# Ordering of the weight-gram, weight-norm and router-score work that shares PSUM bank 7 between TensorE and VectorE

A Trainium2 kernel in raw Bass, reviewed for correctness before it was run.

## The reference

~~~python
import numpy as np
import jax
import jax.numpy as jnp
def _softmax(x, axis=-1):
    return jax.nn.softmax(x, axis=axis)
def _gelu(x):
    return jax.nn.gelu(x, approximate=True)
def _silu(x):
    return jax.nn.silu(x)
def _sigmoid(x):
    return jax.nn.sigmoid(x)
def _layernorm(x, axis=-1, eps=1e-05):
    m = jnp.mean(x, axis=axis, keepdims=True)
    v = jnp.var(x, axis=axis, keepdims=True)
    return (x - m) / jnp.sqrt(v + eps)
def _scatter_add(tgt, idx, src, axis=0):
    return tgt.at[idx].add(src)
def _segment_sum(src, seg, n):
    return jax.ops.segment_sum(src, seg, n)
kernel_name = 'mk_xattn_ffn_d1_seqx_r4_f4103c'
def setup_inputs(seed: int=0):
    np.random.seed(seed)
    _w = jnp.asarray
    def _rec_inputs():
        import jax
        import jax.numpy as jnp
        _rk = jax.random.key(seed)
        x = -7.109e-05 + 0.9999 * jax.random.normal(jax.random.fold_in(_rk, 1), (4, 512, 512), jnp.float32)
        _lenS = 512 - jax.random.randint(jax.random.fold_in(_rk, 7), (4,), 0, max(1, 512 // 4) + 1, jnp.int32)
        _lenS2 = 512 - jax.random.randint(jax.random.fold_in(_rk, 8), (4,), 0, max(1, 512 // 4) + 1, jnp.int32)
        _ctx_512P = jax.random.normal(jax.random.fold_in(_rk, 11), (4, 16, 128), jnp.float32)
        _ctx_512c = jax.random.dirichlet(jax.random.fold_in(_rk, 511), 0.3 * jnp.ones((16,), jnp.float32), (4, 512))
        _ctx_512t = jnp.einsum('bsk,bkd->bsd', _ctx_512c, _ctx_512P)
        _ctx_512t = _ctx_512t * jax.lax.rsqrt(jnp.mean(jnp.square(_ctx_512t)) + 1e-12) * 0.953939
        ctx_512 = 2.81802e-05 + 1.00001 * (_ctx_512t + 0.3 * jax.random.normal(jax.random.fold_in(_rk, 611), (4, 512, 128), jnp.float32))
        return (x, ctx_512)
    x, ctx_512 = _rec_inputs()
    def _L0_xattn_setup():
        import jax, jax.numpy as jnp
        import numpy as np
        EPS = 1e-06
        IMAGE_DIMS = 512
        key = jax.random.key(seed)
        k1, k2, k3 = jax.random.split(key, 3)
        B, I, J, D = (16, 512, 512, 128)
        p = jax.random.normal(k1, (B, I, J), dtype=jnp.float32)
        k_v = jax.random.normal(k2, (B, J, D), dtype=jnp.float32)
        W_k = jax.random.normal(k3, (D, D), dtype=jnp.float32) * (1.0 / np.sqrt(D))
        b_k = jnp.zeros((D,), dtype=jnp.float32)
        ln_gamma = jnp.ones((J,), dtype=jnp.float32)
        ln_beta = jnp.zeros((J,), dtype=jnp.float32)
        return {'p': p, 'k_v': k_v, 'W_k': W_k, 'b_k': b_k, 'ln_gamma': ln_gamma, 'ln_beta': ln_beta}
    _L0_xattn_all = _L0_xattn_setup()
    _L0_xattn_in = {k: v for k, v in _L0_xattn_all.items() if k in ('W_k', 'b_k', 'ln_gamma', 'ln_beta')}
    del _L0_xattn_all
    def _L0_ffn_setup():
        import jax, jax.numpy as jnp
        import numpy as np
        TOP_K = 2
        key = jax.random.key(seed)
        ks = jax.random.split(key, 5)
        B, T, D, E, H = (4, 512, 512, 8, 352)
        s = 1.0 / np.sqrt(D)
        sh = 1.0 / np.sqrt(H)
        return {'x': jax.random.normal(ks[0], (B, T, D), dtype=jnp.float32), 'Wg': jax.random.normal(ks[1], (E, D), dtype=jnp.float32) * s, 'W1': jax.random.normal(ks[2], (E, H, D), dtype=jnp.float32) * s, 'W2': jax.random.normal(ks[3], (E, H, D), dtype=jnp.float32) * s, 'W3': jax.random.normal(ks[4], (E, D, H), dtype=jnp.float32) * sh}
    _L0_ffn_all = _L0_ffn_setup()
    _L0_ffn_in = {k: v for k, v in _L0_ffn_all.items() if k in ('Wg', 'W1', 'W2', 'W3')}
    del _L0_ffn_all
    return {'x': x, 'ctx_512': ctx_512, 'L0_xattn_W_k': _L0_xattn_in['W_k'], 'L0_xattn_b_k': _L0_xattn_in['b_k'], 'L0_xattn_ln_gamma': _L0_xattn_in['ln_gamma'], 'L0_xattn_ln_beta': _L0_xattn_in['ln_beta'], 'L0_ffn_Wg': _L0_ffn_in['Wg'], 'L0_ffn_W1': _L0_ffn_in['W1'], 'L0_ffn_W2': _L0_ffn_in['W2'], 'L0_ffn_W3': _L0_ffn_in['W3']}
def reference(x, ctx_512, L0_xattn_W_k, L0_xattn_b_k, L0_xattn_ln_gamma, L0_xattn_ln_beta, L0_ffn_Wg, L0_ffn_W1, L0_ffn_W2, L0_ffn_W3):
    import jax
    import jax.numpy as jnp
    def _L0_xattn_ref(p, k_v, W_k, b_k, ln_gamma, ln_beta):
        import jax, jax.numpy as jnp
        import numpy as np
        EPS = 1e-06
        IMAGE_DIMS = 512
        kv = k_v @ W_k.T + b_k
        out = jnp.einsum('bij,bjd->bid', p, kv)
        scale = IMAGE_DIMS ** (-0.5)
        sim = jnp.einsum('bid,bjd->bij', out, kv) * scale
        mu = jnp.mean(sim, axis=-1, keepdims=True)
        var = jnp.var(sim, axis=-1, keepdims=True)
        sim = (sim - mu) * jax.lax.rsqrt(var + EPS) * ln_gamma + ln_beta
        attn = jax.nn.softmax(sim, axis=-1)
        return attn
    def _L0_ffn_ref(x, Wg, W1, W2, W3):
        import jax, jax.numpy as jnp
        import numpy as np
        TOP_K = 2
        E = Wg.shape[0]
        scores = jnp.einsum('btd,ed->bte', x, Wg)
        topk_s, topk_i = jax.lax.top_k(scores, TOP_K)
        probs = jax.nn.softmax(topk_s, axis=-1)
        onehot = (topk_i[..., None] == jnp.arange(E)).astype(x.dtype)
        w = jnp.einsum('btk,btke->bte', probs, onehot)
        y = jnp.zeros_like(x)
        for e in range(E):
            h = jax.nn.silu(jnp.einsum('btd,hd->bth', x, W1[e])) * jnp.einsum('btd,hd->bth', x, W2[e])
            y = y + w[..., e:e + 1] * jnp.einsum('bth,dh->btd', h, W3[e])
        return y
    x = x + _L0_xattn_ref(_layernorm(x, axis=-1), ctx_512, L0_xattn_W_k, L0_xattn_b_k, L0_xattn_ln_gamma, L0_xattn_ln_beta)
    x = x + _L0_ffn_ref(_layernorm(x, axis=-1), L0_ffn_Wg, L0_ffn_W1, L0_ffn_W2, L0_ffn_W3)
    return x
_drawn_inputs = setup_inputs
def setup_inputs(seed=0):
    import zlib
    import numpy as np
    out = dict(_drawn_inputs(seed))
    spreads = {'L0_xattn_b_k': (0.0, 2.0),
     'L0_xattn_ln_gamma': (1.0, 0.6),
     'L0_xattn_ln_beta': (0.0, 2.0)}
    factors = {'ctx_512': 2.93, 'L0_xattn_W_k': 5.095}
    for name, (base, spread) in spreads.items():
        noise = np.random.default_rng([zlib.crc32(name.encode()), seed]).standard_normal(out[name].shape)
        drawn = base * np.exp(spread * noise) if base else spread * noise
        out[name] = jnp.asarray(drawn.astype(out[name].dtype))
    for name, factor in factors.items():
        out[name] = (out[name] * factor).astype(out[name].dtype)
    return out
~~~

## The kernel before

This version failed with a data race:

~~~text
PsumBankConflict: PSUM bank conflict (core 0): DVE READ(bank7) and the earlier PE WRITE(bank7) both use PSUM bank 7, partitions 0-31, and nothing orders them: the earlier instruction is PE instruction #55 and engine DVE is only synchronized with PE instructions through #44. Two engines may not access one 2048-byte PSUM bank within the same 32-partition quadrant at the same time, reads included and whether or not their bytes overlap (here partitions 0-127 on PE and 0-127 on DVE): the bank is one single-ported RAM per partition and the hardware does not arbitrate. On trn2 the NEFF runs to completion and NRT reports TRAINIUM_NC_ERROR_TYPE_PSUM_COLLISION (NRT_EXEC_COMPLETED_WITH_ERR, code 1004), a colliding read can return corrupted data and a colliding Activation or DVE write is mostly dropped; measured for every pairing of a PE write, an Activation read or write and a DVE read or write in one block, clean across quadrants and across banks. Order the two with a semaphore wait, or put them on different banks. (neuron-cc's scheduler fences such pairs, in a pass concourse does not run; Tile serializes the accesses to each PSUM bank.)
Prior Instruction I-2569 :  PE Matmult out=[dt.float32@bank7_set+256:[[512, 128], [1, 128]]] in=[dt.bfloat16@W3_set+8193:[[24576, 128], [2, 128]], dt.bfloat16@W3_set+8193:[[24576, 128], [2, 128]]] start_tensor_calc=False stop_tensor_calc=True tile_size=(128, 128) tile_position=(0, 0)  update:S[s_wg]++1
[cut]
~~~

Parts that the change does not touch are left out, as marked.

~~~python
from contextlib import ExitStack
import numpy as np
import concourse.bass as bass
from concourse import mybir
ALU = mybir.AluOpType
ACT = mybir.ActivationFunctionType
F32, F16, BF16, I32, U32 = mybir.dt.float32, mybir.dt.float16, mybir.dt.bfloat16, mybir.dt.int32, mybir.dt.uint32
AX = mybir.AxisListType
P = 128
B, N, D = 4, 512, 512
C = 128
E, H = 8, 352
T = B * N
TPB = N // P
G = T // P
DC = D // P
HCH = [(0, 128), (128, 128), (256, 96)]
HC = len(HCH)
TOPK = 2
NT = (TOPK * T + E * (P - 1)) // P
NQ = NT + 1
ROW = D + 4
XEPS, SEPS = 1e-5, 1e-6
NTHR = T // P
W12N, W3N = DC * 2 * H, HC * D
WH = W12N // 2
RING = 4
WARM_GATHER = 28
NSCALE = 2.0 ** 10
WSCALE = 2.0 ** 15
# ... lines 31 to 34 left out
def build(nc, x, xT, ctxT, wkT, bk, gamma, beta, wgT, w12, w3, out):
    ctx = ExitStack()
    with ctx:
        def sb(name, shape, dt=F32):
            return ctx.enter_context(nc.sbuf_tensor(name, shape, dt))
        def sem(name):
            return ctx.enter_context(nc.semaphore(name))
        bank = [ctx.enter_context(nc.psum_tensor(f"bank{i}", [P, 512], F32)) for i in range(8)]
        n_table = nc.dram_tensor("n_table", [T, ROW], F32, kind="Internal").ap()
# ... lines 44 to 164 left out
        s_w3 = [sem(f"s_w3_{i}") for i in range(E)]
        s_wg, s_wq, s_wqp, s_wmax, s_wrs, s_wsc, s_wrec, s_winv = [
            sem(n) for n in ("s_wg", "s_wq", "s_wqp", "s_wmax", "s_wrs", "s_wsc", "s_wrec", "s_winv")]
        s_hi, s_lo = sem("s_hi"), sem("s_lo")
        s_w3q, s_w3qp, s_w3s, s_w3r, s_w3sc, s_w3rec, s_yinv, s_yt = [
# ... lines 170 to 180 left out
        s_bn, s_mv, s_va, s_al, s_S, s_T, s_L, s_E, s_ei, s_x1 = [
            sem(n) for n in ("s_bn", "s_mv", "s_va", "s_al", "s_S", "s_T", "s_L", "s_E", "s_ei", "s_x1")]
        s_xn, s_sq, s_vd, s_vr, s_rs, s_n, s_nTp, s_nT, s_scp, s_sc, s_top, s_ti = [
            sem(n) for n in ("s_xn", "s_sq", "s_vd", "s_vr", "s_rs", "s_n", "s_nTp", "s_nT", "s_scp", "s_sc", "s_top", "s_ti")]
        s_r = sem("s_r")
        s_oh, s_cntp, s_ohq, s_rq, s_ohr, s_tab, s_et = [
# ... lines 187 to 192 left out
        NCONST = 15
        def hold(eng, site, *waits):
# ... lines 195 to 198 left out
            if eng is nc.vector or eng.engine == nc.vector.engine:
                eng.memset(spare_v[:, site:site + 1], 0.0)
            else:
                eng.tensor_tensor(spare_p[0:1, site:site + 1], half[0:1, :], half[0:1, :], ALU.add)
        def lag(b, i, k):
# ... lines 204 to 206 left out
        def lead(b, i, k=1):
            return (b, i + k) if i + k < TPB else (b + 1, i + k - TPB)
        def real(b):
            return 0 <= b < B
# ... lines 211 to 222 left out
        FIRST, PAIRS = 3, (NT - 2 - 3) // 2
# ... lines 224 to 237 left out
        def _(eng):
# ... lines 239 to 253 left out
            def load_w3(e):
                first = min(E - 1, RING + (e * W3N + W3N - 1) // W12N)
                eng.wait_ge(s_lo, 2 * first + 2)
                eng.dma_start(W3[:, e * W3N:(e + 1) * W3N], w3[e]).then_inc(s_w3[e], 16)
# ... lines 258 to 393 left out
        def _(eng):
# ... lines 395 to 449 left out
                    eng.activation(edl[:, cols], dlt[:, cols], ACT.Exp).then_inc(s_ed, 1)
            def weights(n):
                k, h = n // 2 - 1, n % 2
                if 0 <= k < E:
                    eng.wait_ge(s_wsc, k + 1)
                    eng.activation(Wp[:, 2 * k * W12N + h * WH:2 * k * W12N + (h + 1) * WH], wst[k % RING][:, h * WH:(h + 1) * WH],
                                   ACT.Copy, scale=wscale[:, k:k + 1]).then_inc(s_hi, 1)
            eng.wait_ge(s_key, 16 * 3)
            kv_evac(0)
            kvj_evac(0)
            o_evac(0)
            batches(slot, None, weights)
            for e in range(E):
                eng.wait_ge(s_w3[e], 16)
                wait(eng, s_w3q, e)
                eng.activation(w3junk, W3[:, e * W3N:(e + 1) * W3N], ACT.Square, accum_out=w3sq[:, e:e + 1]).then_inc(s_w3q, 1)
            eng.activation(spare_a[:, 1:2], half[:, :], ACT.Silu)
            def mT_evac(j, r):
                t = 2 * j + r
                if exists(t):
                    eng.wait_ge(s_mTp, t + 1)
                    wait(eng, s_bp, t - 1)
                    eng.activation(nTm[r][:, 0:D], bank[5][:, :], ACT.Copy, scale=NSCALE).then_inc(s_mT, 1)
            def w3_high(t, r, e, c):
                if not exists(t):
                    return
                wait(eng, s_yp, t - 1)
                eng.activation(w3p[r][:, c * D:(c + 1) * D], W3[:, bass.ds(e * W3N + c * D, D)], ACT.Copy,
                               scale=w3sc[:, bass.ds(e, 1)]).then_inc(s_w3h, 1)
            def tile(j, r):
                t = 2 * j + r
                j1, r1 = j + (1 if r else 0), 1 - r
                e = None
                if exists(t):
                    e = eng.value_load(ecoli[0:1, bass.ds(t, 1)], min_val=0, max_val=E - 1)
                    eng.wait_ge(s_ap, t + 1)
                    wait(eng, s_h, t - 1)
                    eng.activation(act_a[r], bank[r][:, 0:H], ACT.Silu, scale=winv[:, bass.ds(e, 1)]).then_inc(s_a, 1)
                if exists(t - 1):
                    eng.wait_ge(s_hTp, t)
                    wait(eng, s_yp, t - 2)
                    eng.activation(hT[1 - r][:, 0, :], bank[6][:, 0:HC * P], ACT.Copy).then_inc(s_hT, 1)
                w3_high(t, r, e, 0)
                w3_high(t, r, e, 1)
                if not second(j1, r1):
                    mT_evac(j1, r1)
                w3_high(t, r, e, 2)
                if exists(t - 1):
                    eng.wait_ge(s_yp, t)
                    eng.wait_ge(s_wm, t)
                    wait(eng, s_sct, 16 * (t - 2))
                    eng.activation(ym[1 - r], bank[4 if r else 7][:, :], ACT.Copy, scale=wm[:, 1 - r:2 - r]).then_inc(s_y, 1)
            eng.wait_ge(s_et, 1)
            eng.wait_ge(s_tab, 1)
            eng.wait_ge(s_winv, 2 * E)
            mT_evac(0, 0)
            mT_evac(0, 1)
            eng.wait_ge(s_w3sc, 1)
            expert_tiles(eng, tile)
        @block.vector
        def _(eng):
            def centre_keys(b):
                eng.wait_ge(s_kv, b + 1)
                eng.tensor_scalar(kneg[:, :], ksum[:, :], -1.0 / N, None, ALU.mult).then_inc(s_kneg, 1)
                eng.wait_ge(s_kneg, b + 1)
                eng.tensor_scalar(kv_s[:, :], kv_s[:, :], kneg[:, 0:1], None, ALU.add).then_inc(s_kvc, 1)
            def gram_copy(b):
                eng.wait_ge(s_Gp, b + 1)
                wait(eng, s_ogp, b)
                eng.tensor_scalar(G_s[:, :], bank[0][:, 0:C], 1.0 / N, None, ALU.mult).then_inc(s_G, 1)
            def square_in(b):
                eng.wait_ge(s_ogp, b + 1)
                eng.wait_ge(s_o, b + 1)
                wait(eng, s_mp, b)
                eng.tensor_tensor(prod_s[:, :], bank[0][:, :], oT_s[:, :], ALU.mult).then_inc(s_prod, 1)
            def mean_square(b):
                eng.wait_ge(s_mp, b + 1)
                eng.tensor_scalar(msq[:, :], bank[1][:, 0:TPB], N * SEPS * XEPS, None, ALU.add).then_inc(s_msq, 1)
            def x_stats(b, i):
                g, k = g_of(b, i), i % 2
                eng.wait_ge(s_xl[i], 16 * (b + 1))
                eng.bn_stats(bn[:, k, :], x_s[:, i, :]).then_inc(s_bn, 1)
                hold(eng, 3, (s_bn, g + 1))
                eng.bn_aggr(mv[:, k, :], bn[:, k, :]).then_inc(s_mv, 1)
            def scale_in(b, i):
                g, k = g_of(b, i), i % 2
                eng.wait_ge(s_mv, g + 1)
                eng.wait_ge(s_msq, b + 1)
                wait(eng, s_al, g - 1)
                eng.tensor_scalar(va[:, k:k + 1], mv[:, k, 1:2], N * SEPS, msq[:, i:i + 1], ALU.mult, ALU.add).then_inc(s_va, 1)
            def router(b):
                cols = bass.ds(b * TPB, TPB)
                eng.wait_ge(s_ti, TPB * (b + 1) + 1)
                eng.tensor_tensor(dlt[:, cols], top[:, :, 1],
                                  top[:, :, 0], ALU.subtract).then_inc(s_dl, 1)
                eng.tensor_copy(wrow[:, cols, 2:4], topi[:, :, 0:2]).then_inc(s_wi, 1)
            def router_weights(b):
                cols = bass.ds(b * TPB, TPB)
                eng.wait_ge(s_ed, b + 1)
                eng.tensor_scalar(wden[:, cols], edl[:, cols], 1.0, None, ALU.add).then_inc(s_wd, 1)
                eng.wait_ge(s_wd, b + 1)
                w1 = wrow[:, cols, 0:1].rearrange("p g a -> p (g a)")
                w2 = wrow[:, cols, 1:2].rearrange("p g a -> p (g a)")
                eng.reciprocal(w1, wden[:, cols]).then_inc(s_w1, 1)
                eng.wait_ge(s_w1, b + 1)
                eng.tensor_tensor(w2, edl[:, cols], w1, ALU.mult).then_inc(s_w2, 1)
            def weight_squares(k):
                eng.wait_ge(s_wg, 2 * k + 2)
                wait(eng, s_wqp, k - 1)
                wait(eng, s_wq, k)
                eng.tensor_tensor_reduce(wjunk[:, :, :], bank[7][:, 2 * P:4 * P].rearrange("p (h m) -> p h m", m=P),
                                         ident[:, None, :].to_broadcast([P, 2, P]), 1.0, 0.0, ALU.mult, ALU.add,
                                         wsq[:, k % 2:k % 2 + 1]).then_inc(s_wq, 1)
            def weight_sums(k):
                eng.wait_ge(s_wqp, k + 1)
                wait(eng, s_wrs, k - 1)
                cols = slice(k % 2, k % 2 + 1)
                eng.tensor_tensor(wsum[:, cols], bank[7][:, E:E + 1], guard[:, 0:1], ALU.max).then_inc(s_wmax, 1)
            def weight_scale(k):
                eng.wait_ge(s_wrs, k + 1)
                r = wrs[:, k % 2:k % 2 + 1]
                eng.tensor_scalar(wscale[:, k:k + 1], r, WSCALE, None, ALU.mult).then_inc(s_wsc, 1)
                eng.tensor_scalar(winvh[:, k:k + 1], r, 2.0 ** 7 / (WSCALE * NSCALE), None, ALU.mult).then_inc(s_winv, 1)
                eng.reciprocal(wrec[:, k % 2:k % 2 + 1], r).then_inc(s_wrec, 1)
                eng.wait_ge(s_wrec, k + 1)
                eng.tensor_scalar(winv[:, k:k + 1], wrec[:, k % 2:k % 2 + 1], 1.0 / (WSCALE * NSCALE), None, ALU.mult).then_inc(s_winv, 1)
            def weights(n):
                if n % 2 == 1 and 0 <= (n - 1) // 2 < E:
                    weight_scale((n - 1) // 2)
                k, h = (n - 3) // 2, (n - 3) % 2
                if 0 <= k < E:
                    eng.wait_ge(s_hi, 2 * k + h + 1)
                    cols = slice(h * WH, (h + 1) * WH)
                    high = Wp[:, 2 * k * W12N:(2 * k + 1) * W12N]
                    low = Wp[:, (2 * k + 1) * W12N:(2 * k + 2) * W12N]
                    eng.scalar_tensor_tensor(low[:, cols], wst[k % RING][:, cols], wscale[:, k:k + 1], high[:, cols],
                                             ALU.mult, ALU.subtract).then_inc(s_lo, 1)
            def slot(b, i):
                if i == 3 and real(b + 1):
                    square_in(b + 1)
                bn_, in_ = lead(b, i)
                if real(bn_):
                    x_stats(bn_, in_)
                    if i < TPB - 1:
                        scale_in(bn_, in_)
                if real(b):
                    g, k = g_of(b, i), i % 2
                    hold(eng, 4, (s_T, g + 1), (s_E, g - 1))
                    eng.tensor_tensor_reduce(L_s[:, k, :], L_s[:, k, :], beta_s[:, :], 1.0, 3.0e38, ALU.add, ALU.min,
                                             lmin[:, k:k + 1]).then_inc(s_L, 1)
                b1, i1 = lag(b, i, 1)
                if real(b1):
                    g, k = g_of(b1, i1), i1 % 2
                    eng.wait_ge(s_E, g + 1)
                    eng.reciprocal(einv[:, k:k + 1], esum[:, k:k + 1]).then_inc(s_ei, 1)
                    eng.wait_ge(s_ei, g + 1)
                    wait(eng, s_stx[k], 16 * (b1 * TPB // 2 + i1 // 2))
                    wait(eng, s_sq, g - 1)
                    wait(eng, s_n, g - 1)
                    eng.scalar_tensor_tensor(x1_s[:, k, :], L_s[:, k, :], einv[:, k:k + 1], x_s[:, i1, :], ALU.mult, ALU.add,
                                             accum_out=xsum[:, k:k + 1]).then_inc(s_x1, 1)
                    eng.wait_ge(s_x1, g + 1)
                    eng.tensor_scalar(xneg[:, k:k + 1], xsum[:, k:k + 1], -1.0 / D, None, ALU.mult).then_inc(s_xn, 1)
                if i == TPB - 1 and real(bn_):
                    mean_square(bn_)
                    scale_in(bn_, in_)
                if i == 2 and real(b + 1):
                    gram_copy(b + 1)
                n = TPB * (b + 1) + i - (TPB - 1)
                weights(n)
                if i == 3 and real(b + 2):
                    centre_keys(b + 2)
                b3, i3 = lag(b, i, 3)
                if real(b3):
                    g = g_of(b3, i3)
                    eng.wait_ge(s_scp, g + 3)
                    eng.wait_ge(s_ti, g + 1)
                    eng.tensor_copy(sc[:, :], bank[7][:, 0:E]).then_inc(s_sc, 1)
                    hold(eng, 5, (s_sc, g + 2))
                    eng.max(top[:, i3, :], sc[:, :]).then_inc(s_top, 1)
                    hold(eng, 6, (s_top, g + 1))
                    eng.max_index(topi[:, i3, :], top[:, i3, :], sc[:, :]).then_inc(s_ti, 1)
                    if i3 == 3:
                        router(b3)
                        if b < B:
                            router_weights(b3)
                if n % 2 == 0 and 0 <= n // 2 < E:
                    weight_sums(n // 2)
                if n % 2 == 1 and 0 < n // 2 + 1 < E:
                    weight_squares(n // 2 + 1)
            eng.memset(spare_v[:, 12:13], 0.0).then_inc(s_scp, 1)
            eng.memset(spare_v[:, 13:14], 0.0).then_inc(s_scp, 1)
            eng.memset(spare_v[:, 14:15], 0.0).then_inc(s_sc, 1)
            eng.memset(spare_v[:, 15:16], 0.0).then_inc(s_ti, 1)
            centre_keys(0)
            eng.wait_ge(s_gam, 16 * 2)
            eng.tensor_scalar(gam_s[:, :], gam_s[:, :], -1.0, None, ALU.mult).then_inc(s_ngam, 1)
            eng.tensor_scalar(beta_s[:, :], beta_s[:, :], -1.0, None, ALU.mult).then_inc(s_ngam, 1)
            gram_copy(0)
            eng.wait_ge(s_const, NCONST)
            weight_squares(0)
            batches(slot)
            steps = [0]
            def then(ins):
                steps[0] += 1
                ins.then_inc(s_r, 1)
                eng.wait_ge(s_r, steps[0])
            eng.wait_ge(s_const, NCONST)
            eng.wait_ge(s_wi, B)
            eng.wait_ge(s_op, B)
            eng.tensor_tensor(oh[:, :, :, :], wrow[:, :, 2:4, None].to_broadcast([P, G, TOPK, E]),
                              iota[:, None, None, 0:E].to_broadcast([P, G, TOPK, E]), ALU.is_equal).then_inc(s_oh, 1)
            router_weights(B - 1)
            eng.wait_ge(s_cntp, 1)
            then(eng.tensor_reduce(cnt[:, :], bank[1][:, 0:G * TOPK * E].rearrange("p (c e) -> p e c", e=E), AX.X, ALU.add))
            then(eng.tensor_tensor(cmp_n[:, :, :], cnt[:, :, None].to_broadcast([P, E, NTHR]),
                                   thr[:, None, :].to_broadcast([P, E, NTHR]), ALU.is_gt))
            then(eng.tensor_reduce(ntile[:, :], cmp_n[:, :, :], AX.X, ALU.add))
            then(eng.tensor_tensor_scan(tend[:, :], ntile[:, :], zero8[:, :], 0.0, ALU.add, ALU.add))
            then(eng.tensor_tensor(start[:, :], tend[:, :], ntile[:, :], ALU.subtract))
            then(eng.tensor_scalar(start[:, :], start[:, :], float(P), None, ALU.mult))
            then(eng.tensor_tensor(base[:, :, :], bank[0][:, 0:G * E].rearrange("p (g e) -> p g e", e=E),
                                   start[:, None, :].to_broadcast([P, G, E]), ALU.add))
            then(eng.tensor_tensor(pick[:, :, :].rearrange("p (g k) e -> p g k e", k=TOPK), oh[:, :, :, :],
                                   base[:, :, None, :].to_broadcast([P, G, TOPK, E]), ALU.mult))
            then(eng.tensor_reduce(pos[:, :], pick[:, :, :], AX.X, ALU.add))
            then(eng.tensor_copy(posi[:, :], pos[:, :]))
            eng.tensor_scalar(ri[:, :], posi[:, :], P - 1, None, ALU.bitwise_and).then_inc(s_r, 1)
            eng.tensor_scalar(qi[:, :], posi[:, :], 7, None, ALU.arith_shift_right).then_inc(s_r, 1)
            steps[0] += 2
            eng.wait_ge(s_r, steps[0])
# ... lines 681 to 691 left out
            then(eng.tensor_reduce(ecol[:, :], cmp_t, AX.X, ALU.add))
            then(eng.tensor_scalar(ecol[:, :], ecol[:, :], float(E - 1), None, ALU.min))
            eng.tensor_copy(ecoli[:, :], ecol[:, :]).then_inc(s_et, 1)
            eng.wait_ge(s_tab, 1)
# ... lines 696 to 713 left out
                eng.scalar_tensor_tensor(w3p[r][:, W3N + c * D:W3N + (c + 1) * D], W3[:, bass.ds(e * W3N + c * D, D)],
                                         w3sc[:, bass.ds(e, 1)], w3p[r][:, c * D:(c + 1) * D], ALU.mult, ALU.subtract).then_inc(s_w3l, 1)
            def low_rows(j, r):
                t = 2 * j + r
                if not exists(t):
                    return
                eng.wait_ge(s_mT, t + 1)
                eng.scalar_tensor_tensor(nTm[r][:, D:2 * D], bank[5][:, :], NSCALE, nTm[r][:, 0:D], ALU.mult,
                                         ALU.subtract).then_inc(s_ml, 1)
            def tile(j, r):
                t = 2 * j + r
                e = None
                if exists(t):
                    e = eng.value_load(ecoli[0:1, bass.ds(t, 1)], min_val=0, max_val=E - 1)
                    eng.wait_ge(s_ng[r], 16 * (j + 1))
                    wait(eng, s_wm, t)
                    eng.tensor_scalar(wsel[:, :], ng[r][:, D + 2:D + 4], ecol[:, bass.ds(t, 1)], yinv[:, bass.ds(e, 1)],
                                      ALU.is_equal, ALU.mult).then_inc(s_ws, 1)
                    hold(eng, 7, (s_ws, t + 1), (s_y, t - 1))
                    eng.tensor_tensor_reduce(wmul[:, :], wsel[:, :], ng[r][:, D:D + 2], 1.0, 0.0, ALU.mult, ALU.add,
                                             wm[:, r:r + 1]).then_inc(s_wm, 1)
                if exists(t - 1):
                    eng.wait_ge(s_hT, t)
                    eng.tensor_tensor(hT[1 - r][:, 1, :], bank[6][:, 0:HC * P], hT[1 - r][:, 0, :], ALU.subtract).then_inc(s_hl, 1)
                w3_low(t, r, e, 0)
                if exists(t):
                    eng.wait_ge(s_a, t + 1)
                    eng.wait_ge(s_bp, t + 1)
                    wait(eng, s_hTp, t - 1)
                    eng.scalar_tensor_tensor(hid[r], bank[2 + r][:, 0:H], winvh[:, bass.ds(e, 1)], act_a[r], ALU.mult, ALU.mult).then_inc(s_h, 1)
                    if not second(j + (1 if r else 0), 1 - r):
                        low_rows(j + (1 if r else 0), 1 - r)
                w3_low(t, r, e, 1)
                w3_low(t, r, e, 2)
            eng.wait_ge(s_et, 1)
            low_rows(0, 0)
            low_rows(0, 1)
            w3_scale()
            eng.wait_ge(s_yinv, 1)
            expert_tiles(eng, tile)
        @block.tensor
        def _(eng):
            def warm(moving, times):
                for _ in range(times):
                    eng.matmul(bank[7][:, 0:moving.shape[-1]], ones16[:, :], moving, start=True, stop=True)
            def keys(b):
                wait(eng, s_prod, b)
                eng.matmul(bank[0][:, :], wk_s[:, :], ctx_s[:, bass.ds(b * N, N)], start=True, stop=True).then_inc(s_kvp, 1)
            def turn_keys(b):
                eng.wait_ge(s_kvc, b + 1)
                wait(eng, s_msq, b)
                for c in range(TPB):
                    mm = eng.transpose(bank[1][:, c * C:(c + 1) * C], kv_s[:, c * P:(c + 1) * P], ident[:, :])
                mm.then_inc(s_kvjp, 1)
            def gram(b):
                eng.wait_ge(s_kvj, b + 1)
                eng.wait_ge(s_kv, b + 1)
                for c in range(TPB):
                    mm = eng.matmul(bank[0][:, 0:C], kvj_s[:, c, :], kvj_s[:, c, :], start=(c == 0), stop=(c == TPB - 1))
                mm.then_inc(s_Gp, 1)
            def outs(b):
                eng.wait_ge(s_xT, 16 * (b + 1))
                eng.wait_ge(s_kvj, b + 1)
                for c in range(DC):
                    mm = eng.matmul(bank[1][:, :], kvj_s[:, c, :], xT_s[:, c * N:(c + 1) * N], start=(c == 0), stop=(c == DC - 1))
                mm.then_inc(s_op, 1)
            def gram_outs(b):
                eng.wait_ge(s_G, b + 1)
                eng.wait_ge(s_o, b + 1)
                eng.matmul(bank[0][:, :], G_s[:, :], oT_s[:, :], start=True, stop=True).then_inc(s_ogp, 1)
            def squares(b):
                eng.wait_ge(s_prod, b + 1)
                for i in range(TPB):
                    mm = eng.matmul(bank[1][:, i:i + 1], prod_s[:, i * P:(i + 1) * P], ones[:, 0:1], start=True, stop=True)
                mm.then_inc(s_mp, 1)
            def sims(b, i):
                g = g_of(b, i)
                eng.wait_ge(s_o, b + 1)
                eng.wait_ge(s_kvg, b + 1)
                wait(eng, s_T, g - TPB + 1)
                eng.matmul(bank[2 + i][:, :], oT_s[:, i * P:(i + 1) * P], kvg_s[:, :], start=True, stop=True).then_inc(s_S, 1)
            def turn_n(b, i):
                if real(b):
                    g, k = g_of(b, i), i % 2
                    eng.wait_ge(s_n, g + 1)
                    wait(eng, s_nT, g)
                    for c in range(DC):
                        mm = eng.transpose(bank[6][:, c * P:(c + 1) * P], n_s[:, k, c * P:(c + 1) * P], ident[:, :])
                    mm.then_inc(s_nTp, 1)
            def weight_norms(k, n):
                wait(eng, s_sc, n - 3 if n > 4 else 0)
                eng.wait_ge(s_wq, k + 1)
                eng.matmul(bank[7][:, E:E + 1], ones[:, :], wsq[:, k % 2:k % 2 + 1], start=True, stop=True).then_inc(s_wqp, 1)
            def weight_gram(k, h):
                eng.wait_ge(s_w[k % RING], 16 * (k // RING + 1))
                wait(eng, s_wq, k)
                pairs = wst[k % RING].bitcast(BF16).rearrange("p (n two) -> p n two", two=2)
                for c in range(h * WH // P, (h + 1) * WH // P):
                    cols = pairs[:, c * P:(c + 1) * P, 1]
                    mm = eng.matmul(bank[7][:, (2 + h) * P:(3 + h) * P], cols, cols, start=(c == h * WH // P),
                                    stop=(c == (h + 1) * WH // P - 1))
                mm.then_inc(s_wg, 1)
            def slot(b, i):
                draining = b >= B
                n = TPB * (b + 1) + i - (TPB - 1)
                if draining:
                    turn_n(*lag(b, i, 2))
                if i == 3 and real(b + 1):
                    squares(b + 1)
                if i == 1 and real(b + 1):
                    gram(b + 1)
                if n % 2 == 0 and 0 <= n // 2 < E:
                    weight_norms(n // 2, n)
                if n % 2 == 1 and 0 <= n // 2 < E:
                    eng.wait_ge(s_wmax, n // 2 + 1)
                b3, i3 = lag(b, i, 3)
                if real(b3):
                    g = g_of(b3, i3)
                    eng.wait_ge(s_nT, g + 1)
                    eng.wait_ge(s_sc, g + 1)
                    for c in range(DC):
                        mm = eng.matmul(bank[7][:, 0:E], nT_s[:, i3 % 2, c * P:(c + 1) * P], wg_s[:, c, :], start=(c == 0), stop=(c == DC - 1))
                    mm.then_inc(s_scp, 1)
                ba, ia = lead(b, i, 2)
                if real(ba) and i != 2:
                    sims(ba, ia)
                if not draining:
                    turn_n(*lag(b, i, 2))
                if i == 1 and real(b + 1):
                    outs(b + 1)
                if i == 2 and real(b + 1):
                    gram_outs(b + 1)
                    sims(ba, ia)
                if i == 3 and real(b + 2):
                    keys(b + 2)
                if i == 0 and real(b + 1):
                    turn_keys(b + 1)
                if n >= 0 and n // 2 + 1 < E:
                    weight_gram(n // 2 + 1, n % 2)
            eng.wait_ge(s_const, NCONST)
            eng.wait_ge(s_key, 16 * 3)
            keys(0)
            turn_keys(0)
            gram(0)
            outs(0)
            gram_outs(0)
            sims(0, 0)
            weight_gram(0, 0)
            weight_gram(0, 1)
            eng.wait_ge(s_cin, 16 * 2)
            batches(slot)
            eng.wait_ge(s_oh, 1)
            eng.matmul(bank[0][:, 0:G * E], below[:, :], oh[:, :, 0, :], start=True, stop=False)
            for s in range(1, G):
                for k in range(TOPK):
                    eng.matmul(bank[0][:, s * E:G * E], ones16[:, :], oh[:, 0:G - s, k, :], start=False,
                               stop=False, skip_group_check=True)
            eng.matmul(bank[0][:, 0:G * E], below[:, :], oh[:, :, 1, :], start=False, stop=True)
            eng.matmul(bank[1][:, 0:G * TOPK * E], ones16[:, :], oh[:, :, :, :].rearrange("p g k e -> p (g k e)"),
                       start=True, stop=True).then_inc(s_cntp, 1)
            eng.wait_ge(s_rq, 1)
            for c in range(G * TOPK):
                if c % G == 0:
                    eng.wait_ge(s_ohr, c // G + 1)
                mm = eng.matmul(bank[2][:, 0:NQ], oh_r[:, c, :], oh_q[:, c, :], start=(c == 0), stop=(c == G * TOPK - 1))
            mm.then_inc(s_tab, 1)
            warm(oh[:, :, :, :].rearrange("p g k e -> p (g k e)"), WARM_GATHER)
            def turn_rows(j, r):
                if not exists(2 * j + r):
                    return
                t = 2 * j + r
                eng.wait_ge(s_ng[r], 16 * (j + 1))
                wait(eng, s_mT, t)
                wait(eng, s_ml, t)
                for c in range(DC):
                    mm = eng.transpose(bank[5][:, c * P:(c + 1) * P], ng[r][:, c * P:(c + 1) * P], ident[:, :])
                mm.then_inc(s_mTp, 1)
            def up(e, which, r):
                for c in range(DC):
                    n_high, n_low = [nTm[r][:, k * D + c * P:k * D + (c + 1) * P] for k in range(2)]
                    w_high, w_low = [Wp[:, bass.ds(e * (2 * W12N) + (k * W12N + (2 * c + which) * H), H)] for k in range(2)]
                    for k, (n_, w_) in enumerate(((n_high, w_high), (n_high, w_low), (n_low, w_high))):
                        mm = eng.matmul(bank[2 * which + r][:, 0:H], n_, w_, start=(c == 0 and k == 0),
                                        stop=(c == DC - 1 and k == 2))
                return mm
            def tile(j, r):
                t = 2 * j + r
                if exists(t):
                    e = eng.value_load(ecoli[0:1, bass.ds(t, 1)], min_val=0, max_val=E - 1)
                    eng.wait_ge(s_ml, t + 1)
                    wait(eng, s_a, t - 1)
                    up(e, 0, r).then_inc(s_ap, 1)
                if exists(t - 1):
                    eng.wait_ge(s_h, t)
                    wait(eng, s_hl, t - 1)
                    for c, (h0, n) in enumerate(HCH):
                        mm = eng.transpose(bank[6][0:n, c * P:(c + 1) * P], hid[1 - r][:, h0:h0 + n], ident[:, :])
                    mm.then_inc(s_hTp, 1)
                if exists(t):
                    wait(eng, s_h, t - 1)
                    up(e, 1, r).then_inc(s_bp, 1)
                if not second(j + (1 if r else 0), 1 - r):
                    turn_rows(j + (1 if r else 0), 1 - r)
                if exists(t - 1):
                    eng.wait_ge(s_w3l, HC * t)
                    eng.wait_ge(s_hl, t)
                    wait(eng, s_y, t - 2)
                    for c, (h0, n) in enumerate(HCH):
                        h_high, h_low = [hT[1 - r][0:n, k, c * P:(c + 1) * P] for k in range(2)]
                        w_high, w_low = [w3p[1 - r][0:n, k * W3N + c * D:k * W3N + (c + 1) * D] for k in range(2)]
                        for k, (h_, w_) in enumerate(((h_high, w_high), (h_low, w_high), (h_high, w_low))):
                            mm = eng.matmul(bank[4 if r else 7][:, :], h_, w_, start=(c == 0 and k == 0),
                                            stop=(c == HC - 1 and k == 2))
                    mm.then_inc(s_yp, 1)
            eng.wait_ge(s_et, 1)
            eng.wait_ge(s_lo, 2 * E)
            turn_rows(0, 0)
            turn_rows(0, 1)
            eng.wait_ge(s_w3q, E)
            eng.matmul(bank[4][:, 0:E], ones[:, :], w3sq[:, :], start=True, stop=True).then_inc(s_w3qp, 1)
            expert_tiles(eng, tile)
def kernel(x, ctx_512, L0_xattn_W_k, L0_xattn_b_k, L0_xattn_ln_gamma, L0_xattn_ln_beta, L0_ffn_Wg, L0_ffn_W1, L0_ffn_W2, L0_ffn_W3):
    import concourse.bacc as bacc
    from concourse.bass_utils import run_bass_kernel_spmd
    def chunks(a):
        return np.ascontiguousarray(a.reshape(-1, P, a.shape[-1]).transpose(1, 0, 2))
    x = np.asarray(x)
    w1, w2, w3 = np.asarray(L0_ffn_W1), np.asarray(L0_ffn_W2), np.asarray(L0_ffn_W3)
    w12 = np.stack([w1.transpose(0, 2, 1), w2.transpose(0, 2, 1)], axis=2)
    w3t = w3.transpose(0, 2, 1)
    arrays = {
        "x": np.ascontiguousarray(x.reshape(T, D)),
        "xT": np.stack([chunks(x[b].T).reshape(P, DC * N) for b in range(B)]),
        "ctxT": np.ascontiguousarray(np.asarray(ctx_512).reshape(T, C).T),
        "wkT": np.ascontiguousarray(np.asarray(L0_xattn_W_k).T),
        "bk": np.asarray(L0_xattn_b_k).reshape(P, 1),
        "gamma": np.asarray(L0_xattn_ln_gamma).reshape(1, N),
        "beta": np.asarray(L0_xattn_ln_beta).reshape(1, N),
        "wgT": chunks(np.asarray(L0_ffn_Wg).T),
        "w12": np.stack([chunks(w12[e].reshape(D, 2 * H)).reshape(P, DC * 2 * H) for e in range(E)]),
        "w3": np.stack([chunks(np.concatenate([w3t[e], np.zeros((HC * P - H, D), w3t.dtype)])).reshape(P, W3N) for e in range(E)]),
    }
    nc = bacc.Bacc("TRN2", target_bir_lowering=False, num_devices=1)
    aps = [nc.dram_tensor(f"in_{k}", v.shape, F32, kind="ExternalInput").ap() for k, v in arrays.items()]
    out = nc.dram_tensor("out_0", [T + P, D], F32, kind="ExternalOutput").ap()
    build(nc, *aps, out)
    r = run_bass_kernel_spmd(nc, [{f"in_{k}": v for k, v in arrays.items()}], core_ids=[0])
    return r.results[0]["out_0"][:T].reshape(B, N, D)
~~~

## The change

The change removes the bank 7 conflict between VectorE's read of the weight norms and TensorE's next weight-gram group. TensorE now issues `weight_gram` early in each slot, right after the norm matmul or the `s_wmax` wait and ahead of the router-score matmul, behind a wait on `s_sc` for the score copy. On the VectorE side `weight_sums` also waits on `s_wg`, so it reads the bank only after the gram group of its own slot has finished. The two engines are meant to take strict turns on the bank.

~~~diff
--- before.py
+++ after.py
@@ -561,8 +561,9 @@
                                          ident[:, None, :].to_broadcast([P, 2, P]), 1.0, 0.0, ALU.mult, ALU.add,
                                          wsq[:, k % 2:k % 2 + 1]).then_inc(s_wq, 1)
             def weight_sums(k):
                 eng.wait_ge(s_wqp, k + 1)
+                eng.wait_ge(s_wg, min(2 * k + 3, 2 * E))
                 wait(eng, s_wrs, k - 1)
                 cols = slice(k % 2, k % 2 + 1)
                 eng.tensor_tensor(wsum[:, cols], bank[7][:, E:E + 1], guard[:, 0:1], ALU.max).then_inc(s_wmax, 1)
             def weight_scale(k):
@@ -825,8 +826,11 @@
                 if n % 2 == 0 and 0 <= n // 2 < E:
                     weight_norms(n // 2, n)
                 if n % 2 == 1 and 0 <= n // 2 < E:
                     eng.wait_ge(s_wmax, n // 2 + 1)
+                if n >= 0 and n // 2 + 1 < E:
+                    wait(eng, s_sc, n - 2 if n > 2 else 0)
+                    weight_gram(n // 2 + 1, n % 2)
                 b3, i3 = lag(b, i, 3)
                 if real(b3):
                     g = g_of(b3, i3)
                     eng.wait_ge(s_nT, g + 1)
@@ -847,10 +851,8 @@
                 if i == 3 and real(b + 2):
                     keys(b + 2)
                 if i == 0 and real(b + 1):
                     turn_keys(b + 1)
-                if n >= 0 and n // 2 + 1 < E:
-                    weight_gram(n // 2 + 1, n % 2)
             eng.wait_ge(s_const, NCONST)
             eng.wait_ge(s_key, 16 * 3)
             keys(0)
             turn_keys(0)
~~~

## The check

The check is the build for the chip, then a run in the instruction-level simulator with its race detector on. The run must end, and the outputs must be finite and agree with the reference within bounds. The ways it can end:

A. it passes
B. a data race: two accesses to the same memory (SBUF, PSUM or DRAM) that nothing orders, a PSUM bank conflict among them
C. a semaphore race: a wait that different increments can meet, or an increment or clear that is not ordered with a wait and can change what the wait sees
D. deadlock or hang: instructions wait on each other for ever, whether the build finds the cycle, the simulator stops, or the run times out
E. NaN or inf turns up in an output or on the way
F. wrong values: finite, but they differ from the reference by more than the check allows
G. a read of memory that was never written or still holds another tile's data, or an access out of bounds
H. the build refuses the kernel: no space, an operand or instruction that the hardware rules do not allow, or a check of the builder such as low-precision accumulation
I. the chip stops the program with an error

## The review, before the run

**Slot numbering.** `n = TPB * (b + 1) + i - (TPB - 1)` equals 4b+i+1. The scores handled in a slot belong to `lag(b, i, 3)`, so g3 = n-4, first at n=4 (b=0, i=3, g3=0).

**Bank 7, who touches it.** In the slots TensorE writes columns 0:8 (scores), column 8 (norms) and 256:512 (gram). VectorE reads all three. The Trainium skill's PSUM page says that two engines on one bank and quadrant collide even at disjoint columns, so every pair needs an order.

**`s_wg` against the new VectorE wait.** The prologue gives 2, and slot n raises it to n+3 for n=0..13, ending at 16. `weight_sums(k)` runs in slot n=2k and waits for `min(2 * k + 3, 2 * E)`. That is 3 at n=0, 15 at n=12 and 16 at n=14, where slot 13 has already delivered 16. The counts are reachable and the reported conflict is closed.

**Odd slots.** `eng.wait_ge(s_wmax, n // 2 + 1)` stands before the gram, so the norm read is over before the bank is written. The score copy precedes `weight_sums` in VectorE order, so it is covered as well.

**Even slots.** `weight_norms` waits `s_wq >= k + 1`. `weight_squares` is the last VectorE reader of bank 7 in the slot before, so that slot's score copy is covered too.

**`s_sc` against the new TensorE wait: the least trusted place.** In the code shown, `s_sc` gets 1 from the memset of `spare_v[:, 14:15]` and 1 per score copy. After the copy of g it reads g+2, which agrees with `hold(eng, 5, (s_sc, g + 2))`. The score matmul of g waits for g+1, meaning all earlier copies.

The moved block has `wait(eng, s_sc, n - 2 if n > 2 else 0)`. With g3 = n-4, n-2 is g3+2: the copy of the same slot's own scores. Those scores are issued after this block in the same TensorE program.

Trip by trip:
- n=0, 1, 2: the value is 0, so there is no wait.
- n=3: the value is 1, met by the memset.
- n=4: `weight_norms(2, 4)` passes once `s_wq` is 3. Then `weight_gram(3, 0)` is held by `s_sc >= 2`.
- VectorE at n=4 reaches `eng.wait_ge(s_scp, g + 3)` with g=0 and needs 3. Only the two memsets have arrived, so it holds 2.
- The third `s_scp` increment is the score matmul of g=0, which sits behind the blocked gram on TensorE.

TensorE waits for VectorE's copy, and the copy waits for TensorE's scores. No code shown gives another increment to either semaphore, and an extra one in the omitted lines would contradict the holds at g+2 and g+3. The neighbouring `weight_norms` uses `n - 3`, the previous slot's copy. That value would be live here too, and already implied by the `s_wmax` and `s_wq` waits.

**Could something fail earlier?**
- n=0: norms, gram(1,0), then the sums read after `s_wg >= 3`.
- n=1: `s_wmax >= 1`, gram(1,1), then squares(1) after `s_wg >= 4`.
- n=2: `s_wq >= 2`, norms, gram(2,0), then sums after `s_wg >= 5`.
- n=3: `s_wmax >= 2`, gram(2,1), then squares(2) after `s_wg >= 6`.

Each bank 7 pair is ordered up to the stall. `wsq` has two columns, guarded by `s_wqp >= k - 1`. `wsum` is guarded by `s_wrs >= k - 1`. Ring entries 0 to 3 are first loads. `keys(1)` follows the gram at n=0, but that gram needs only the prologue's `s_wq` and a DMA, so no earlier cycle exists. `square_in(1)` comes first in VectorE's slot 4, so `squares(1)` is satisfied.

**Numerics, shapes, space.** No operand, shape or allocation changes. The expert phase is not reached.

Chances: A 2%, B 3%, C 1%, D 92%, E 0.5%, F 0.5%, G 0.5%, H 0.4%, I 0.1%.

Forecast: D

## The result

The version deadlocked.

~~~text
DeadlockException: Deadlock detected!
simulate(): machine quiescent with 7 timeline(s) still parked — deadlock:
  core 0 I-1481: parked on SemWait { wait: SyncWait { sync_type: semaphore, id: 150, ant_name: Some("s_kv"), wait_mode: sem_ge_imm, wait_value: Some(3), wait_reg: None }, receive_overhead_ns: 7 }
  core 0 I-1483: parked on DeviceAcquire { device: Engine { engine: DVE, component: WAIT_STAGE }, role: OTHER, parts: DeviceParts { mask: 65535, mode: 0 } }
  core 0 I-1485: parked on DeviceAcquire { device: Engine { engine: DVE, component: WAIT_STAGE }, role: OTHER, parts: DeviceParts { mask: 65535, mode: 0 } }
  core 0 I-261: parked on SemWait { wait: SyncWait { sync_type: semaphore, id: 172, ant_name: Some("s_va"), wait_mode: sem_ge_imm, wait_value: Some(6), wait_reg: None }, receive_overhead_ns: 8 }
  core 0 I-2667: parked on SemWait { wait: SyncWait { sync_type: semaphore, id: 189, ant_name: Some("s_sc"), wait_mode: sem_ge_imm, wait_value: Some(2), wait_reg: None }, receive_overhead_ns: 12 }
  core 0 I-696: parked on SemWait { wait: SyncWait { sync_type: semaphore, id: 149, ant_name: Some("s_kvp"), wait_mode: sem_ge_imm, wait_value: Some(3), wait_reg: None }, receive_overhead_ns: 4 }
  core 0 I-88: parked on SemWait { wait: SyncWait { sync_type: semaphore, id: 179, ant_name: Some("s_x1"), wait_mode: sem_ge_imm, wait_value: Some(4), wait_reg: None }, receive_overhead_ns: 0 }
  Core 0: PE waits for DVE, DVE waits for ACT, ACT waits for PE.
  The program has branches, so an instruction said to be still to come may never run.
  Core 0: PE is stuck at I-2667 (EventSemaphore, just before kernel.py:814): s_sc (Sem189) is 1 and must be >= 2. DVE I-1486 (TensorCopy, kernel.py:628) would add 1, but comes 3 instructions after I-1481, where DVE is stuck; 15 more instructions would add to it.
  Core 0: DVE is stuck at I-1481 (TensorScalarPtr, kernel.py:513): s_kv (Sem150) is 2 and must be >= 3. ACT I-697 (Activation, kernel.py:401) would add 1, but comes 1 instruction after I-696, where ACT is stuck; 1 more instruction would add to it.
  Core 0: ACT is stuck at I-696 (EventSemaphore, just before kernel.py:401): s_kvp (Sem149) is 2 and must be >= 3. PE I-2696 (Matmult, kernel.py:762) would add 1, but comes 24 instructions after I-2667, where PE is stuck; 1 more instruction would add to it.
  Core 0: PL is stuck at I-261 (EventSemaphore, just before kernel.py:322): s_va (Sem172) is 5 and must be >= 6. DVE I-1502 (TensorScalarPtr, kernel.py:539) would add 1, but comes 11 instructions after I-1481, where DVE is stuck; 10 more instructions would add to it.
[cut]
~~~

## The repair

A later version passed the same check. Against the failing version:

~~~diff
--- before.py
+++ after.py
@@ -822,19 +822,19 @@
                 if i == 3 and real(b + 1):
                     squares(b + 1)
                 if i == 1 and real(b + 1):
                     gram(b + 1)
                 if n % 2 == 0 and 0 <= n // 2 < E:
                     weight_norms(n // 2, n)
                 if n % 2 == 1 and 0 <= n // 2 < E:
                     eng.wait_ge(s_wmax, n // 2 + 1)
                 if n >= 0 and n // 2 + 1 < E:
-                    wait(eng, s_sc, n - 2 if n > 2 else 0)
+                    wait(eng, s_sc, n - 3 if n > 4 else 0)
                     weight_gram(n // 2 + 1, n % 2)
                 b3, i3 = lag(b, i, 3)
                 if real(b3):
                     g = g_of(b3, i3)
                     eng.wait_ge(s_nT, g + 1)
                     eng.wait_ge(s_sc, g + 1)
                     for c in range(DC):
                         mm = eng.matmul(bank[7][:, 0:E], nT_s[:, i3 % 2, c * P:(c + 1) * P], wg_s[:, c, :], start=(c == 0), stop=(c == DC - 1))
                     mm.then_inc(s_scp, 1)
~~~

## Why

**The lines.** The failing version placed this block in TensorE's `slot`, ahead of the scores and ahead of `keys`:

`wait(eng, s_sc, n - 2 if n > 2 else 0)`
`weight_gram(n // 2 + 1, n % 2)`

A slot has n = 4b + i + 1 and handles the scores of g = n - 4. One memset adds 1 to `s_sc`, and each score copy adds 1, so `s_sc` reads g + 2 after the copy of g. The value n - 2 therefore asks for the copy of the same slot's own scores. TensorE issues those scores only after this block.

At n = 3 the value is 1, which the memset supplies. At n = 4 (b = 0, i = 3) it is 2, which only the copy of g = 0 supplies. The tool agrees: "s_sc (Sem189) is 1 and must be >= 2".

**Which wait this is.** The scores of g = 1 also wait for 2, but they belong to slot 5. The tool puts the `keys` matmul 24 instructions after the stuck one, with `s_kvp` still at 2, so that matmul is `keys(2)`, which belongs to slot 4. In TensorE's slot 4, the new wait is the one that asks `s_sc` for 2.

**The printed ring, in code order.**
- TensorE, slot 4: the `s_sc` wait, then the scores, then `keys(b + 2)` with b = 0.
- ScalarE waits for `s_kvp` to reach 3 before the activation that would raise `s_kv` to 3.
- VectorE, slot 4: `centre_keys(2)`, whose `eng.wait_ge(s_kv, b + 1)` needs 3, then the score copy.

TensorE is held before `keys(2)`, so ScalarE does not get the keys of batch 2. VectorE stops in `centre_keys(2)` and never reaches the copy TensorE wants. The message says the same: "PE waits for DVE, DVE waits for ACT, ACT waits for PE". `s_va` at 5 fits VectorE being in slot 4: `scale_in` has run for g = 0 to 4 and precedes `centre_keys` there.

A second, shorter ring lies behind it. The copy of g = 0 needs `s_scp` at 3, the memsets give 2, and the third increment is the score matmul behind the blocked wait. The run did not get that far. GpSimd (PL), waiting for `s_va`, is stuck only because VectorE is.

**The repair.** One line changes, to `n - 3 if n > 4 else 0`. At n = 4 it asks for 0. From n = 5 it asks for g + 1, the copy made in slot n - 1, whose scores TensorE issued in slot n - 1. The wait no longer depends on anything behind it in TensorE's program, so both rings are gone. That is a cure: the cycle itself is removed, and the repaired version passed with the race detector on.

The bank order does not suffer. In odd slots the `s_wmax` wait, and in even slots the `s_wq` wait of `weight_norms`, already place the gram after VectorE's last bank 7 read of the slot before. The same slot's copy follows the scores, which follow the gram.

**What the repair keeps.** The added `eng.wait_ge(s_wg, min(2 * k + 3, 2 * E))` and the block's early position both remain in the passing version. Position and value do interact: at the end of the slot, after scores and `keys`, n - 2 would not wait on work behind it (not run).

**Not settled.** By the argument above the repaired `s_sc` wait looks redundant; a version without it was not run. The bodies of `wait`, `lag` and ScalarE's key evacuation are left out; their behaviour is inferred from the calls and the tool's counts.

## On a chip

The chip would hang as well, because the cycle is in the program's own waits and no timing can break it. This rests on the code, and on the Trainium skill's "Debugging Trainium Hangs", which lists an unsatisfiable set of semaphore waits as a cause of kernel hangs and describes the execution timeout that ends them. No chip run is shown.

## The review in hindsight

The review was right, and the deciding step was translating n - 2 into g3 + 2: "the copy of the same slot's own scores. Those scores are issued after this block in the same TensorE program." It also named n = 4 as the first trip to bite, with `s_sc` at 1 against 2, which the tool printed.

One real flaw lies in the path. It wrote "VectorE at n=4 reaches `eng.wait_ge(s_scp, g + 3)`". VectorE does not reach it. In the same slot, before the copy, stands `if i == 3 and real(b + 2):` with `centre_keys(b + 2)`, which waits for `s_kv` at 3. That count comes through ScalarE from `keys(2)`, and TensorE issues `keys(2)` after the blocked wait.

The review checked `keys(1)` at n = 0 and did not repeat the check for `keys(2)` at n = 4. Reading VectorE's slot from the top with b = 0 and i = 3 would have shown the `centre_keys(2)` wait and so pointed to the three-engine ring the tool reports. The ring it described is a genuine second one behind that, so the forecast did not depend on the slip.

## What to carry to other kernels

When a block moves earlier in an engine's program and carries a semaphore wait, turn the wait value into the exact increment that meets it, then check that nothing leading to that increment sits later in the same engine's program. Do this for the first trip on which the value is live, since seeds and zero cases can hide it for several trips. Follow the other engine from the top of its slot too: here an unrelated hand-off (`keys` to `centre_keys`) closed the ring before the expected one could.
